# A change to a kernel

A Trainium2 kernel in raw Bass. Each change is traced through the code before it is run; then its result is given, and at the end why.

## The inputs

From the reference program:

~~~python
kernel_name = 'mk_xattn_ffn_d2_seqx_r8_806e46'
~~~

The reference program's inputs, by name, type and shape:

~~~text
x: float32 [4, 256, 256]
itok_BxS_13_99985: int32 [4, 256]
ctx_2048: float32 [4, 256, 256]
mask_BxS2_bk0: bool [4, 256]
L0_ffn_gate_w: float32 [32, 256]
L0_ffn_w11: float32 [32, 128, 256]
L0_ffn_w33: float32 [32, 128, 256]
L0_ffn_w22: float32 [32, 256, 128]
L0_ffn_sw1: float32 [256, 256]
L0_ffn_sw2: float32 [256, 256]
L0_ffn_sw3: float32 [256, 256]
L1_ffn_router_w: float32 [256, 8]
L1_ffn_gate_up_w: float32 [8, 256, 256]
L1_ffn_down_w: float32 [8, 128, 256]
L1_ffn_shared_gate_w: float32 [256, 128]
L1_ffn_shared_up_w: float32 [256, 128]
L1_ffn_shared_down_w: float32 [128, 256]
~~~

## The kernel

This version passes the check below. Parts that the changes do not touch are left out, as marked.

~~~python
from contextlib import ExitStack
import concourse.bass as bass
from concourse import mybir
P = 128
F32 = mybir.dt.float32
F32R = mybir.dt.float32r
I32 = mybir.dt.int32
U32 = mybir.dt.uint32
U8 = mybir.dt.uint8
ALU = mybir.AluOpType
ACT = mybir.ActivationFunctionType
AX_X = mybir.AxisListType.X
EPS = 1e-5
VOCAB = 12500
ROUTE_SCALE = 2.5
GROUPS, TOP_GROUPS, TOP_K0, TOP_K1 = 8, 4, 6, 2
MASKED = 1e30
def block_kernel(nc, x_in, tok_in, ctx_in, ctxT_in, mask_in, gate0_in, w0_in, gate1_in, w1_in, out):
    B, S, D = x_in.shape
    T = B * S
    NT = T // P
    HW = T // 2
    TH = NT // 2
    NP = NT // 2
    C = D // P
    NEX, M = ctx_in.shape[:2]
    FC = M // P
    NA = NEX * FC
    U = [w0_in.shape[0], w1_in.shape[0]]
    E = [gate0_in.shape[2], gate1_in.shape[2]]
    SH = [U[0] - E[0], U[1] - E[1]]
    BK = [1, 3]
    GU = 4 * P
    WC = GU + D
# ... lines 35 to 39 left out
    with ExitStack() as stack:
        def sb(name, shape, dt=F32):
            return stack.enter_context(nc.sbuf_tensor(name, shape, dt))
        def sem(name):
            return stack.enter_context(nc.semaphore(name))
        ps = stack.enter_context(nc.psum_tensor("ps", [P, 8, HW], F32))
# ... lines 46 to 49 left out
        def y_bank(c, h):
            return ps[:, 4 + 2 * c + h, :]
# ... lines 52 to 55 left out
        hT = sb("hT", [P, C, T])
# ... lines 57 to 69 left out
        ctxT_hi = sb("ctxT_hi", [P, NEX, C, M], F32R)
        ctxT_lo = sb("ctxT_lo", [P, NEX, C, M], F32R)
# ... lines 72 to 76 left out
        w_hi = sb("w_hi", [P, 2, WC], F32R)
        w_lo = sb("w_lo", [P, 2, WC], F32R)
# ... lines 79 to 83 left out
        act_hi = sb("act_hi", [P, 2, 2, HW], F32R)
        act_lo = sb("act_lo", [P, 2, 2, HW], F32R)
        gate = [sb(f"gate{l}", [P, C, E[l]]) for l in range(2)]
        iota_i = sb("iota_i", [P, E[0]], I32)
        iota_f = sb("iota_f", [P, E[0]])
        scores = sb("scores", [P, NT, E[0]])
        gmax = sb("gmax", [P, NT, GROUPS])
        top_v = sb("top_v", [P, NT, 8])
        top_i = sb("top_i", [P, NT, 8], U32)
        top_f = sb("top_f", [P, NT, 8])
        g_eq = sb("g_eq", [P, NT, GROUPS, TOP_GROUPS])
        g_in = sb("g_in", [P, NT, GROUPS])
        s_in = sb("s_in", [P, NT, E[0]])
        s_cand = sb("s_cand", [P, NT, E[0]])
        w_sum = sb("w_sum", [P, NT])
        w_rec = sb("w_rec", [P, NT])
        at_least = sb("at_least", [P, NT, E[0]])
        tied = sb("tied", [P, NT, E[0]])
        behind = sb("behind", [P, NT, E[0]])
        ctok = [sb(f"ctok{l}", [P, NT, 32]) for l in range(2)]
        ctrn = [sb(f"ctrn{l}", [P, NT, 32]) for l in range(2)]
# ... lines 105 to 120 left out
        ctxT_loaded = [sem(f"ctxT_loaded{e}") for e in range(NEX)]
        ctx_loaded, tok_loaded = sem("ctx_loaded"), sem("tok_loaded")
        mask_loaded, gates_loaded = sem("mask_loaded"), sem("gates_loaded")
        ident_ready, iota_ready, mask_ready = sem("ident_ready"), sem("iota_ready"), sem("mask_ready")
# ... lines 125 to 138 left out
        lo_done = [sem(f"hT_lo_done{k}") for k in range(4)]
        hT_done = [sem(f"hT_done{k}") for k in range(4)]
# ... lines 141 to 144 left out
        act_done = [sem(f"act_done{j}") for j in range(3)]
        act_hi_done = [sem(f"act_hi_done{j}") for j in range(3)]
        act_lo_done = [sem(f"act_lo_done{j}") for j in range(3)]
        down_done = [sem(f"down_done{j}") for j in range(3)]
# ... lines 149 to 152 left out
        wgu_lo = [sem(f"wgu_lo{l}") for l in range(2)]
        wdn_hi = [sem(f"wdn_hi{l}") for l in range(2)]
        wdn_lo = [sem(f"wdn_lo{l}") for l in range(2)]
# ... lines 156 to 162 stand in the diff
        e_done, eT_done, eT_copied, pv_done = sem("e_done"), sem("eT_done"), sem("eT_copied"), sem("pv_done")
        rec_done, escale_done = sem("rec_done"), sem("escale_done")
        stored = sem("stored")
        x_v = x_in.rearrange("b s d -> (b s) d").rearrange("(t p) d -> p t d", p=P)
        out_v = out.rearrange("b s d -> (b s) d").rearrange("(t p) d -> p t d", p=P)
        UNIT_FIRST = [(0, 0), (0, 1), (1, 0), (1, 1)]
# ... lines 169 to 177 stand in the diff
            def load_x(p):
                sp.dma_start(x[:, 2 * p:2 * p + 2, :], x_v[:, 2 * p:2 * p + 2, :]).then_inc(x_loaded[p], 16)
            def load_ctxT(e):
                sp.dma_start(ctxT_sb[:, e, :, :], ctxT_in[e].rearrange("(c p) m -> p c m", p=P))\
                  .then_inc(ctxT_loaded[e], 16)
            def load_w(l, n, s):
                sp.dma_start(w_raw[:, s, :], W[l][n, :, :]).then_inc(w_loaded[l][s], 16)
            def load_w_again(l, n, s):
                sp.wait_ge(wgu_lo[l], n - 1)
                sp.wait_ge(wdn_lo[l], n - 1)
                load_w(l, n, s)
            def load_c_row(l, n, s):
                rows = cT_dram[l].rearrange("(q e) x -> e q x", q=4)
                sp.dma_start(coef[:, s, :, :], rows[n - SH[l], :, :].partition_broadcast(P))\
                  .then_inc(c_loaded[l][s], 16)
            def load_c(l, n, s):
# ... lines 194 to 200 stand in the diff
            load_x(1)
            load_ctxT(0)
            load_x(2)
            load_x(3)
            sp.dma_start(tok[:, :], tok_in.partition_broadcast(P)).then_inc(tok_loaded, 16)
            for e in range(1, NEX):
# ... lines 207 to 209 left out
            sp.dma_start(gate[0][:, :, :], gate0_in).then_inc(gates_loaded, 16)
            sp.dma_start(gate[1][:, :, :], gate1_in).then_inc(gates_loaded, 16)
            sp.dma_start(ctx_sb[:, :, :, :], ctx_in.rearrange("b (c p) d -> p b c d", p=P)).then_inc(ctx_loaded, 16)
            sp.dma_start(mask_w[:, :, :], mask_in.partition_broadcast(P)).then_inc(mask_loaded, 16)
# ... lines 214 to 222 left out
            sp.wait_ge(wgu_lo[0], U[0])
            sp.wait_ge(wdn_lo[0], U[0])
# ... lines 225 to 228 left out
            sp.wait_ge(act_done[1], 2 * U[0])
# ... lines 230 to 235 left out
            for p in range(NP):
                sp.wait_ge(x_new[4], p + 1)
                sp.dma_start(out_v[:, 2 * p:2 * p + 2, :], x[:, 2 * p:2 * p + 2, :]).then_inc(stored, 16)
            sp.wait_ge(stored, 16 * NP)
        @block.gpsimd
        def _(pool):
# ... lines 242 to 244 left out
            pool.affine_select(out=ident[:, :], in_=ident[:, :], compare_op=ALU.not_equal, fill=1.0,
                               base=0, pattern=[[-1, P]], channel_multiplier=1).then_inc(ident_ready, 1)
            pool.iota(iota_i[:, :], pattern=[[1, E[0]]], base=0, channel_multiplier=0).then_inc(iota_ready, 1)
            pool.wait_ge(neghalf_ready, 1)
            def inverse_std(k, p):
                r = slice(2 * p, 2 * p + 2)
                pool.wait_ge(mv_done[k], 2 * p + 2)
                pool.tensor_scalar(veps[:, r], meanvar[:, r, 1], EPS, None, ALU.add).then_inc(ve_done[k], 1)
                pool.wait_ge(ve_done[k], p + 1)
                pool.tensor_tensor(rstd[:, r], veps[:, r], neghalf[:, :], ALU.pow).then_inc(rs_done[k], 1)
                pool.wait_ge(rs_done[k], p + 1)
# ... lines 256 to 289 stand in the diff
                            inverse_std(k, p)
        @block.scalar
        def _(a):
            def round_gate_up(l, q, s, reuse=True):
                a.wait_ge(w_loaded[l][s], 16 * q + 16)
                if reuse:
                    a.wait_ge(gu_done[l + 1], 4 * q + 2 * s - 2)
                a.activation(w_hi[:, s, 0:GU], w_raw[:, s, 0:GU], ACT.Copy).then_inc(wgu_hi[l], 1)
            def round_down(l, q, s, reuse=True):
# ... lines 299 to 306 stand in the diff
                t = 2 * p + 1
                a.wait_ge(sh_done[k], p + 1)
                a.activation(hn[:, t, :], x[:, t, :], ACT.Identity, bias=shift[:, t:t + 1],
                             scale=rstd[:, t:t + 1]).then_inc(h_odd[k], 1)
            def turned_hi(k, h):
                a.wait_ge(h_turned[k], h + 1)
                for c in range(C):
                    a.activation(hT_hi[:, c, half(h)], y_bank(c, h), ACT.Copy).then_inc(hi_done[k], 1)
            def turned_whole(k, h):
                a.wait_ge(h_turned[k], h + 1)
                for c in range(C):
# ... lines 318 to 323 stand in the diff
            def silu(j, g, b, src, fresh=False):
                if not fresh:
                    a.wait_ge(act_done[j], g - 1)
                a.activation(sil[:, b, :], src, ACT.Silu).then_inc(sil_done[j], 1)
            def silu_gate(j, g, b, fresh=False):
                a.wait_ge(gate_done[j], g + 1)
                silu(j, g, b, gate_bank(b), fresh)
# ... lines 331 to 333 left out
            def round_act(j, g, b, n, s, h, reuse=True):
                a.wait_ge(act_done[j], g + 1)
                if reuse:
                    a.wait_ge(down_done[j], 2 * n + h - 3)
                a.activation(act_hi[:, s, h, :], act[:, b, :], ACT.Copy).then_inc(act_hi_done[j], 1)
            def step(l, q, s):
# ... lines 340 to 342 left out
                for h in range(2):
                    if l == 1:
                        silu_gated(2 * n + h, h)
                    else:
                        silu_gate(1, 2 * n + h, h)
                for h in range(2):
                    round_act(l + 1, 2 * n + h, h, n, s, h)
            def tail(l):
                j, k, N = l + 1, BK[l] + 1, U[l]
                g0 = 2 * N - 4
                round_gate_up(l, (N - 1) // 2, (N - 1) % 2)
                round_down(l, (N - 2) // 2, N % 2)
                groups = last_groups(N)
                for first in (0, 2):
                    for g, n, h in groups[first:first + 2]:
                        if l == 1:
                            silu_gated(g, g % 2)
                        else:
# ... lines 361 to 367 stand in the diff
                                norm_odd(k, 0)
                    if first == 0:
                        for g, n, h in groups[0:2]:
                            round_act(j, g, g % 2, n, n % 2, h)
                        round_down(l, (N - 1) // 2, (N - 1) % 2)
# ... lines 373 to 379 stand in the diff
            a.wait_ge(neghalf_ready, 1)
            a.activation(warm[:, :], neghalf[:, :], ACT.Silu)
            norm_odd(0, 0)
            round_ctxT(0)
# ... lines 384 to 386 left out
            norm_odd(0, 3)
            turned_hi(0, 1)
# ... lines 389 to 428 stand in the diff
                    step(0, q, s)
            tail(0)
            for i in range(NT + 2):
# ... lines 432 to 438 left out
                if i >= 1 and i - 1 < NT:
                    t = i - 1
                    a.wait_ge(eT_done, t + 1)
                    a.activation(exT[:, t, :, :], ps[:, 2 + t % 2, 0:M].rearrange("p (c q) -> p c q", c=FC),
                                 ACT.Copy).then_inc(eT_copied, 1)
# ... lines 444 to 456 left out
            a.wait_ge(logits_done[1], 1)
            a.activation(scores[:, :, 0:E[1]], y_bank(1, 0)[:, 0:NT * E[1]].rearrange("p (t e) -> p t e", e=E[1]),
                         ACT.Copy).then_inc(scores_done[1], 1)
            round_act(2, 0, 0, 0, 0, 0, False)
            a.wait_ge(route[1], NT)
            a.activation(probs[:, :, :], top_v[:, :, 0:TOP_K1], ACT.Sigmoid).then_inc(probs_done, 1)
# ... lines 463 to 476 left out
        def _(v):
# ... lines 478 to 498 left out
            def turned_lo(k, h):
                for c in range(C):
                    v.wait_ge(hi_done[k], 2 * h + c + 1)
                    v.tensor_tensor(hT_lo[:, c, half(h)], y_bank(c, h) if k == 0 else hT[:, c, half(h)],
                                    hT_hi[:, c, half(h)].bitcast(F32),
                                    ALU.subtract).then_inc(lo_done[k], 1)
            def rest_gate_up(l, n, s):
                v.wait_ge(wgu_hi[l], n + 1)
                v.tensor_tensor(w_lo[:, s, 0:GU], w_raw[:, s, 0:GU], w_hi[:, s, 0:GU].bitcast(F32),
                                ALU.subtract).then_inc(wgu_lo[l], 1)
            def rest_down(l, n, s):
                v.wait_ge(wdn_hi[l], n + 1)
                v.tensor_tensor(w_lo[:, s, GU:WC], w_raw[:, s, GU:WC], w_hi[:, s, GU:WC].bitcast(F32),
                                ALU.subtract).then_inc(wdn_lo[l], 1)
            def plain(j, g, b, fresh=False):
                v.wait_ge(sil_done[j], g + 1)
                v.wait_ge(gu_done[j], g + 1)
                if not fresh:
                    v.wait_ge(act_lo_done[j], g - 1)
                v.tensor_tensor(act[:, b, :], sil[:, b, :], up_bank(b), ALU.mult).then_inc(act_done[j], 1)
# ... lines 519 to 536 left out
            def routed(l, groups):
# ... lines 538 to 559 left out
            def tail(l):
                k, N = BK[l] + 1, U[l]
# ... lines 562 to 574 left out
            def rest_ctxT(e):
                v.wait_ge(ctx_hi_done, e + 1)
                v.tensor_tensor(ctxT_lo[:, e, :, :], ctxT_sb[:, e, :, :], ctxT_hi[:, e, :, :].bitcast(F32),
                                ALU.subtract).then_inc(ctx_lo_done, 1)
# ... lines 579 to 585 left out
            turned_lo(0, 0)
# ... lines 587 to 589 left out
            for h in range(2):
                v.tensor_scalar(ge1[:, half(h)], tok[:, half(h)], float(PER_EXPERT), None, ALU.is_ge)\
                 .then_inc(ge_done, 1)
                if h == 1:
                    turned_lo(0, 1)
                v.wait_ge(ge_done, 3 * h + 1)
                v.scalar_tensor_tensor(ge2[:, half(h)], tok[:, half(h)], float(2 * PER_EXPERT), ge1[:, half(h)],
                                       ALU.is_ge, ALU.add).then_inc(ge_done, 1)
                v.wait_ge(ge_done, 3 * h + 2)
# ... lines 599 to 702 stand in the diff
            v.tensor_scalar(mask_big[:, :, :], mask_f[:, :, :], -1.0, -MASKED, ALU.add, ALU.mult).then_inc(mask_ready, 1)
            v.tensor_reduce(valid[:, :], mask_f[:, :, :], AX_X, ALU.max).then_inc(mask_ready, 1)
            v.wait_ge(mask_ready, 3)
            with v.Fori(1, U[0] // 2 - 1) as q:
# ... lines 707 to 711 left out
            for i in range(NT + 4):
                if i < NT:
                    b = i // 2
                    v.wait_ge(s_done, i + 1)
                    v.scalar_tensor_tensor(sc1[:, i, :], ps[:, i % 2, 0:M], -float(D) ** -0.5, mask_f[:, b, :],
                                           ALU.mult, ALU.mult).then_inc(sc1_done, 1)
# ... lines 718 to 731 left out
                if i >= 3 and i - 3 < NT:
                    t = i - 3
                    p = t // 2
                    if t % 2 == 0:
                        v.wait_ge(e_done, t + 2)
                        v.reciprocal(erec[:, t:t + 2], esum[:, t:t + 2]).then_inc(rec_done, 1)
# ... lines 738 to 761 left out
            four = [P, NT, E[1], TOP_K1]
# ... lines 763 to 787 left out
        def _(pe):
            def split_product(dst, w_h, w_l, m_h, m_l, start, stop):
                pe.matmul(dst, w_h, m_h, start=start, stop=False)
                pe.matmul(dst, w_h, m_l, start=False, stop=False)
                return pe.matmul(dst, w_l, m_h, start=False, stop=stop)
            def turn_sums(k, h):
                pe.wait_ge(y_evac[k], 2 * h + 2)
                for t in range(TH * h, TH * h + TH):
                    p = t // 2
                    for c in range(C):
                        at = D * (t % 2) + P * c
                        mm = pe.transpose(y_bank(p % 2, h)[:, at:at + P], yT[:, c, P * t:P * t + P], ident[:, :])
                    if t % 2 == 1:
                        mm.then_inc(y_turned[k], 1)
            def turn_norm(k, h):
                if k in (1, 2):
                    pe.wait_ge(x_new[k], 2 * h + 2)
                elif k == 3:
                    pe.wait_ge(x_new[3], TH * h + TH)
                for t in range(TH * h, TH * h + TH):
                    if t % 2 == 0:
                        pe.wait_ge(h_even[k], t // 2 + 1)
                    else:
                        pe.wait_ge(h_odd[k], t // 2 + 1)
                    for c in range(C):
# ... lines 813 to 824 stand in the diff
                                           hT_lo[:, c, half(h)], c == 0, c == C - 1)
                    if o == 0:
                        mm.then_inc(gate_done[l + 1], 1)
                mm.then_inc(gu_done[l + 1], 1)
            def unit_up(l, n, s, before="routed"):
# ... lines 830 to 846 stand in the diff
                groups = last_groups(N)
                def up(i):
                    g, n, h = groups[i]
                    gate_up(l, g, g % 2, n % 2, h)
                def down_last(i):
                    g, n, h = groups[i]
                    s = n % 2
                    down(j, g, s, h, w_hi[:, s, GU:WC], w_lo[:, s, GU:WC], last=(n == N - 1))
                pe.wait_ge(wgu_lo[l], N)
                up(0)
                up(1)
                unit_down(l, N - 3, (N - 3) % 2)
                up(2)
                pe.wait_ge(wdn_lo[l], N - 1)
                down_last(0)
                pe.wait_ge(wdn_lo[l], N)
                down_last(1)
                up(3)
                turn_sums(k, 0)
                down_last(2)
                if k < 4:
# ... lines 868 to 888 stand in the diff
                for c in range(C):
                    w = slice(P * f, P * f + P)
# ... lines 891 to 939 stand in the diff
                for s in range(2):
                    unit_up(0, 2 * q + s, s)
                    unit_down(0, 2 * q - 1 + s, 1 - s)
            tail(0)
            pe.wait_ge(ctx_loaded, 16)
            def score(t):
                pe.wait_ge(hT_done[2], 2 * (t // TH) + 2)
                if t >= 2:
                    pe.wait_ge(sc1_done, t - 1)
                for c in range(C):
                    mm = pe.matmul(ps[:, t % 2, 0:M], hT[:, c, P * t:P * t + P], ctxT_sb[:, t // 2, c, :],
                                   start=(c == 0), stop=(c == C - 1))
                mm.then_inc(s_done, 1)
            def turn_exp(t):
# ... lines 954 to 956 left out
                for c in range(FC):
                    mm = pe.transpose(ps[:, 2 + t % 2, P * c:P * c + P], ex[:, t, P * c:P * c + P], ident[:, :])
                mm.then_inc(eT_done, 1)
            def readout(t):
                pe.wait_ge(eT_copied, t + 1)
                if t % TH == 0:
                    pe.wait_ge(hT_done[2], 2 * (t // TH) + 2)
                if t % TH >= 2:
                    pe.wait_ge(x_new[3], t - 1)
                for c in range(FC):
                    mm = pe.matmul(y_bank(t % 2, t // TH)[:, 0:D], exT[:, t, c, :], ctx_sb[:, t // 2, c, :],
                                   start=(c == 0), stop=(c == FC - 1))
                mm.then_inc(pv_done, 1)
            score(0)
            score(1)
            for t in range(2, NT + 3):
# ... lines 973 to 976 left out
                if t == 2:
                    turn_norm(2, 1)
                if t >= 3:
                    readout(t - 3)
                if t == NT:
                    turn_norm(3, 0)
            pe.wait_ge(wgu_lo[1], 1)
# ... lines 984 to 993 stand in the diff
            with pe.Fori(1, (U[1] - 2) // 2) as q:
                for s in range(2):
                    unit_up(1, 2 * q + s, s)
                    unit_down(1, 2 * q - 1 + s, 1 - s)
            unit_up(1, U[1] - 3, 0)
            unit_down(1, U[1] - 4, 1)
            tail(1)
def kernel(x, itok_BxS_13_99985, ctx_2048, mask_BxS2_bk0, L0_ffn_gate_w, L0_ffn_w11, L0_ffn_w33, L0_ffn_w22,
# ... lines 1002 to 1009 left out
    def units(gate, up, down):
# ... lines 1011 to 1049 left out
~~~

## The check

Each version is built for the chip and then run in the instruction-level simulator with its race detector on. The run must end, and the outputs must be finite and agree with the reference within bounds. A version can fail by a data race, a semaphore race, a deadlock, NaN or inf, wrong values, a read of memory that it has not written, or a refusal by the build. The simulator fills memory that was never written with NaN and refuses most reads of bytes that still belong to an earlier tile. The race detector takes semaphore waits and drains, with what follows from them, as order. Queue order serves between TensorE's matmuls and transposes, except in the row-tile case below; on another engine it does not order a compute instruction's write after an earlier compute instruction's read, whatever the distance. It also counts as data races, when nothing orders them, two engines on one PSUM bank and 32-partition quadrant, reads included; two matmuls from different row tiles of one tiling mode into one bank and quadrant; and two Pool instructions in which different Q7 cores both read or both write the same 16 partitions, the cores being counted from each operand's start partition. A wait on an engine's compute instruction covers its earlier compute instructions. Most reads of SBUF or PSUM bytes last written under another tensor's name are refused, padding included.

## Change 1, to the kernel above

~~~diff
--- before.py
+++ after.py
@@ -156,7 +156,7 @@
         logits_done = [sem(f"logits_done{l}") for l in range(2)]
         scores_done = [sem(f"scores_done{l}") for l in range(2)]
         route = [sem(f"route_step{l}") for l in range(2)]
-        probs_done = sem("probs_done")
+        probs_done, iota_done = sem("probs_done"), sem("iota_f_done")
         ctrn_done = [sem(f"ctrn_done{l}") for l in range(2)]
         c_stored = [sem(f"c_stored{l}") for l in range(2)]
         s_done, sc1_done, sc2_done = sem("s_done"), sem("sc1_done"), sem("sc2_done")
@@ -169,9 +169,6 @@
         HALF_FIRST = [(0, 0), (1, 0), (0, 1), (1, 1)]
         def last_groups(n_units):
             return [(2 * n_units - 4 + i, n_units - 2 + u, h) for i, (u, h) in enumerate(HALF_FIRST)]
-        a_groups = [(i, u, h) for i, (u, h) in enumerate(HALF_FIRST)]
-        a_groups += [(2 * n + h, n, h) for n in range(2, NA - 2) for h in range(2)]
-        a_groups += last_groups(NA)
         block = stack.enter_context(nc.Block())
         @block.sync
         def _(sp):
@@ -194,7 +191,7 @@
                 sp.wait_ge(act_done[l + 1], 2 * n - 2)
                 load_c_row(l, n, s)
             def store_c(l):
-                sp.wait_ge(ctrn_done[l], 1)
+                sp.wait_ge(ctrn_done[l], 2 - l)
                 sp.dma_start(cT_dram[l], ctrn[l][:, :, :].rearrange("p t j -> p (t j)")).then_inc(c_stored[l], 16)
                 sp.wait_ge(c_stored[l], 16)
             load_x(0)
@@ -256,34 +253,42 @@
                 t = 2 * p + 1
                 pool.tensor_scalar(shift[:, t:t + 1], meanvar[:, t, 0:1], rstd[:, t:t + 1], -1.0,
                                    ALU.mult, ALU.mult).then_inc(sh_done[k], 1)
-            def split_act(j, g, b, n, s, h, reuse):
+            def split_act(j, g, b, s, h, read):
                 pool.wait_ge(act_hi_done[j], g + 1)
-                if reuse:
-                    pool.wait_ge(down_done[j], 2 * n + h - 3)
+                if read is not None:
+                    pool.wait_ge(down_done[j], read)
                 pool.tensor_tensor(act_lo[:, s, h, :], act[:, b, :], act_hi[:, s, h, :].bitcast(F32),
                                    ALU.subtract).then_inc(act_lo_done[j], 1)
+            def split_a(g):
+                split_act(0, g, g % 2, g // 2 % 2, g % 2, g - 3 if g >= 4 else None)
             for p in range(NP):
                 inverse_std(0, p)
-            for g, n, h in a_groups[:-1]:
-                split_act(0, g, g % 2, n, n % 2, h, n >= 2)
+            for g in range(NA + 5):
+                split_a(g)
             inverse_std(1, 0)
             inverse_std(1, 1)
-            split_act(0, 2 * NA - 1, 1, NA - 1, 1, 1, True)
+            for g in range(NA + 5, 2 * NA):
+                split_a(g)
             inverse_std(1, 2)
+            split_act(1, 0, 0, 0, 0, None)
             inverse_std(1, 3)
+            split_act(1, 1, 1, 1, 0, None)
+            split_act(1, 2, 0, 0, 1, None)
+            split_act(1, 3, 1, 1, 1, None)
             for l in range(2):
                 j = l + 1
-                for g, (n, h) in enumerate(UNIT_FIRST if l else HALF_FIRST):
-                    split_act(j, g, g % 2, n, n, h, False)
+                if l == 1:
+                    for g, (n, h) in enumerate(UNIT_FIRST):
+                        split_act(j, g, h, n, h, None)
                 with pool.Fori(1, (U[l] - 2) // 2) as q:
                     for s in range(2):
                         for h in range(2):
-                            split_act(j, 4 * q + 2 * s + h, h, 2 * q + s, s, h, True)
+                            split_act(j, 4 * q + 2 * s + h, h, s, h, 4 * q + 2 * s + h - 3)
                 if l == 1:
-                    split_act(j, 2 * U[l] - 6, 0, U[l] - 3, 0, 0, True)
-                    split_act(j, 2 * U[l] - 5, 1, U[l] - 3, 0, 1, True)
+                    split_act(j, 2 * U[l] - 6, 0, 0, 0, 2 * U[l] - 9)
+                    split_act(j, 2 * U[l] - 5, 1, 0, 1, 2 * U[l] - 8)
                 for g, n, h in last_groups(U[l]):
-                    split_act(j, g, g % 2, n, n % 2, h, True)
+                    split_act(j, g, g % 2, n % 2, h, 2 * n + h - 3)
                 if l == 0:
                     for k in (2, 3):
                         for p in range(NP):
@@ -299,8 +304,8 @@
                 if reuse:
                     a.wait_ge(down_done[l + 1], 4 * q + 2 * s - 2)
                 a.activation(w_hi[:, s, GU:WC], w_raw[:, s, GU:WC], ACT.Copy).then_inc(wdn_hi[l], 1)
-            def evac_y(k, j, units, h):
-                a.wait_ge(down_done[j], 2 * units - 2 + 2 * h)
+            def evac_y(k, j, downs, h):
+                a.wait_ge(down_done[j], downs)
                 for c in range(C):
                     a.activation(yT[:, c, half(h)], y_bank(c, h), ACT.Copy).then_inc(y_evac[k], 1)
             def norm_odd(k, p):
@@ -318,6 +323,8 @@
                     a.activation(hT[:, c, half(h)], y_bank(c, h), ACT.Copy).then_inc(hT_done[k], 1)
             def turned_both(k, h):
                 turned_whole(k, h)
+                rounded(k, h)
+            def rounded(k, h):
                 for c in range(C):
                     a.wait_ge(hT_done[k], 2 * h + c + 1)
                     a.activation(hT_hi[:, c, half(h)], hT[:, c, half(h)], ACT.Copy).then_inc(hi_done[k], 1)
@@ -361,7 +368,7 @@
                             silu_gate(j, g, g % 2)
                         if g == g0 + 2:
                             round_act(j, g, 0, n, n % 2, h)
-                            evac_y(k, j, N, 0)
+                            evac_y(k, j, 2 * N - 2, 0)
                         elif g == g0 + 3:
                             round_act(j, g, 1, n, n % 2, h)
                             if k < 4:
@@ -373,7 +380,7 @@
                 if k < 4:
                     norm_odd(k, 1)
                     turned_whole(k, 0)
-                evac_y(k, j, N, 1)
+                evac_y(k, j, 2 * N, 1)
             def round_ctxT(e):
                 a.wait_ge(ctxT_loaded[e], 16)
                 a.activation(ctxT_hi[:, e, :, :], ctxT_sb[:, e, :, :], ACT.Copy).then_inc(ctx_hi_done, 1)
@@ -389,40 +396,56 @@
             def silu_a(g):
                 a.wait_ge(gu_done[0], g + 1)
                 silu(0, g, g % 2, ps[:, g % 4, :], fresh=(g < 2))
-            for g in range(0, 2 * NA - 2, 2):
+            def round_a(g):
+                a.wait_ge(act_done[0], g + 1)
+                if g >= 4:
+                    a.wait_ge(down_done[0], g - 3)
+                a.activation(act_hi[:, g // 2 % 2, g % 2, :], act[:, g % 2, :], ACT.Copy).then_inc(act_hi_done[0], 1)
+            def sigmoid_scores(h):
+                a.wait_ge(logits_done[0], h + 1)
+                a.activation(scores[:, TH * h:TH * h + TH, :],
+                             y_bank(1, h)[:, 0:TH * E[0]].rearrange("p (t e) -> p t e", e=E[0]),
+                             ACT.Sigmoid).then_inc(scores_done[0], 1)
+            for g in range(NA + 4):
                 silu_a(g)
-                silu_a(g + 1)
-                if g % 4 == 0 and g // 4 + 1 < NEX:
-                    round_ctxT(g // 4 + 1)
-                for i, n, h in a_groups[g:g + 2]:
-                    round_act(0, i, i % 2, n, n % 2, h, n >= 2)
-            round_gate_up(0, 0, 0, False)
-            round_down(0, 0, 0, False)
-            round_gate_up(0, 0, 1, False)
-            silu_a(2 * NA - 2)
-            silu_a(2 * NA - 1)
+                if g % 2 == 0 and g // 2 + 1 < NEX:
+                    round_ctxT(g // 2 + 1)
+                if g >= 1:
+                    round_a(g - 1)
+                if g == 6:
+                    round_gate_up(0, 0, 0, False)
+                    round_down(0, 0, 0, False)
+                if g == 8:
+                    round_gate_up(0, 0, 1, False)
+                    round_down(0, 0, 1, False)
+            round_a(NA + 3)
             evac_y(1, 0, NA, 0)
-            round_act(0, 2 * NA - 2, 0, NA - 2, 0, 1)
-            round_act(0, 2 * NA - 1, 1, NA - 1, 1, 1)
+            silu_a(NA + 4)
+            round_a(NA + 4)
+            silu_a(NA + 5)
+            round_a(NA + 5)
             norm_odd(1, 0)
             norm_odd(1, 1)
-            evac_y(1, 0, NA, 1)
-            turned_both(1, 0)
+            silu_a(NA + 6)
+            turned_whole(1, 0)
+            round_a(NA + 6)
+            rounded(1, 0)
+            silu_a(NA + 7)
+            round_a(NA + 7)
+            sigmoid_scores(0)
+            evac_y(1, 0, 2 * NA, 1)
+            silu_gate(1, 0, 0, fresh=True)
+            round_act(1, 0, 0, 0, 0, 0, False)
             norm_odd(1, 2)
+            silu_gate(1, 1, 1, fresh=True)
             norm_odd(1, 3)
+            round_act(1, 1, 1, 1, 1, 0, False)
             turned_both(1, 1)
-            silu_gate(1, 0, 0, fresh=True)
-            silu_gate(1, 1, 1, fresh=True)
-            a.wait_ge(logits_done[0], 1)
-            a.activation(scores[:, :, :], y_bank(1, 0)[:, 0:NT * E[0]].rearrange("p (t e) -> p t e", e=E[0]),
-                         ACT.Sigmoid).then_inc(scores_done[0], 1)
-            round_act(1, 0, 0, 0, 0, 0, False)
-            round_act(1, 1, 1, 1, 1, 0, False)
+            sigmoid_scores(1)
             silu_gate(1, 2, 0)
+            round_act(1, 2, 0, 0, 0, 1, False)
             silu_gate(1, 3, 1)
             round_gate_up(0, 1, 0)
-            round_down(0, 0, 1, False)
-            round_act(1, 2, 0, 0, 0, 1, False)
             round_act(1, 3, 1, 1, 1, 1, False)
             with a.Fori(1, U[0] // 2 - 1) as q:
                 for s in range(2):
@@ -599,104 +622,126 @@
                 v.scalar_tensor_tensor(eid[:, half(h)], tok[:, half(h)], float(3 * PER_EXPERT), ge2[:, half(h)],
                                        ALU.is_ge, ALU.add).then_inc(ge_done, 1)
             v.wait_ge(ge_done, 6)
-            def masked(g, n, h):
-                b = g % 2
+            def masked(g):
+                b, n, h = g % 2, g % NA, g // NA
                 times_up(0, g, b, ps[:, g % 4, :])
-                if g % 4 == 1 and g // 4 + 1 < NEX:
-                    rest_ctxT(g // 4 + 1)
                 v.wait_ge(prod_done[0], g + 1)
                 if g >= 2:
                     v.wait_ge(act_lo_done[0], g - 1)
                 v.scalar_tensor_tensor(act[:, b, :], eid[:, half(h)], float(n // FC), prod[:, b, :],
                                        ALU.is_equal, ALU.mult).then_inc(act_done[0], 1)
-            for g, n, h in a_groups[:-2]:
-                masked(g, n, h)
-            rest_gate_up(0, 0, 0)
-            rest_down(0, 0, 0)
-            rest_gate_up(0, 1, 1)
-            masked(*a_groups[-2])
-            masked(*a_groups[-1])
+            STEPS = 8 + 4 * TH + 9
+            K = TOP_K0 - 1
+            three = [P, TH, E[0]]
+            def route_groups(h):
+                r, at = slice(TH * h, TH * h + TH), STEPS * h
+                v.wait_ge(scores_done[0], h + 1)
+                v.tensor_reduce(gmax[:, r, :], scores[:, r, :].rearrange("p t (g j) -> p t g j", g=GROUPS), AX_X,
+                                ALU.max).then_inc(route[0], 1)
+                v.wait_ge(route[0], at + 1)
+                for t in range(TH):
+                    v.max(top_v[:, TH * h + t, :], gmax[:, TH * h + t, :]).then_inc(route[0], 1)
+                for t in range(TH):
+                    v.wait_ge(route[0], at + 2 + t)
+                    v.max_index(top_i[:, TH * h + t, :], top_v[:, TH * h + t, :],
+                                gmax[:, TH * h + t, :]).then_inc(route[0], 1)
+                at += 1 + 2 * TH
+                v.wait_ge(route[0], at)
+                v.tensor_copy(top_f[:, r, :], top_i[:, r, :]).then_inc(route[0], 1)
+                v.wait_ge(route[0], at + 1)
+                four = [P, TH, GROUPS, TOP_GROUPS]
+                v.tensor_tensor(g_eq[:, r, :, :],
+                                iota_f[:, 0:GROUPS].unsqueeze(1).unsqueeze(3).to_broadcast(four),
+                                top_f[:, r, 0:TOP_GROUPS].unsqueeze(2).to_broadcast(four),
+                                ALU.is_equal).then_inc(route[0], 1)
+                v.wait_ge(route[0], at + 2)
+                v.tensor_reduce(g_in[:, r, :], g_eq[:, r, :, :], AX_X, ALU.add).then_inc(route[0], 1)
+                v.wait_ge(route[0], at + 3)
+                four = [P, TH, GROUPS, E[0] // GROUPS]
+                sc_v, si_v, ca_v = (a[:, r, :].rearrange("p t (g j) -> p t g j", g=GROUPS)
+                                    for a in (scores, s_in, s_cand))
+                v.tensor_tensor(si_v, sc_v, g_in[:, r, :].unsqueeze(3).to_broadcast(four),
+                                ALU.mult).then_inc(route[0], 1)
+                v.tensor_scalar(gmax[:, r, :], g_in[:, r, :], -1.0, None, ALU.add).then_inc(route[0], 1)
+                v.wait_ge(route[0], at + 5)
+                v.tensor_tensor(ca_v, si_v, gmax[:, r, :].unsqueeze(3).to_broadcast(four),
+                                ALU.add).then_inc(route[0], 1)
+            def route_experts(h):
+                r, at = slice(TH * h, TH * h + TH), STEPS * h + 2 * TH + 7
+                v.wait_ge(route[0], at)
+                for t in range(TH):
+                    v.max(top_v[:, TH * h + t, :], s_cand[:, TH * h + t, :]).then_inc(route[0], 1)
+                for t in range(TH):
+                    v.wait_ge(route[0], at + 1 + t)
+                    v.max_index(top_i[:, TH * h + t, :], top_v[:, TH * h + t, :],
+                                s_cand[:, TH * h + t, :]).then_inc(route[0], 1)
+                v.tensor_reduce(w_sum[:, r], top_v[:, r, 0:TOP_K0], AX_X, ALU.add).then_inc(route[0], 1)
+                v.tensor_tensor(at_least[:, r, :], s_cand[:, r, :], top_v[:, r, K:K + 1].to_broadcast(three),
+                                ALU.is_ge).then_inc(route[0], 1)
+                v.tensor_tensor(tied[:, r, :], s_cand[:, r, :], top_v[:, r, K:K + 1].to_broadcast(three),
+                                ALU.is_equal).then_inc(route[0], 1)
+            def route_weights(h):
+                r, at = slice(TH * h, TH * h + TH), STEPS * h + 4 * TH + 7
+                v.wait_ge(route[0], at + 1)
+                v.reciprocal(w_rec[:, r], w_sum[:, r]).then_inc(route[0], 1)
+                v.tensor_copy(top_f[:, r, :], top_i[:, r, :]).then_inc(route[0], 1)
+                v.wait_ge(route[0], at + 5)
+                v.tensor_tensor(behind[:, r, :], iota_f[:, :].unsqueeze(1).to_broadcast(three),
+                                top_f[:, r, K:K + 1].to_broadcast(three), ALU.is_gt).then_inc(route[0], 1)
+                v.scalar_tensor_tensor(s_in[:, r, :], scores[:, r, :], ROUTE_SCALE,
+                                       w_rec[:, r].unsqueeze(2).to_broadcast(three), ALU.mult, ALU.mult)\
+                 .then_inc(route[0], 1)
+                v.wait_ge(route[0], at + 7)
+                v.tensor_tensor(tied[:, r, :], tied[:, r, :], behind[:, r, :], ALU.mult).then_inc(route[0], 1)
+                v.wait_ge(route[0], at + 8)
+                v.tensor_tensor(at_least[:, r, :], at_least[:, r, :], tied[:, r, :],
+                                ALU.subtract).then_inc(route[0], 1)
+                v.wait_ge(route[0], at + 9)
+                v.tensor_tensor(ctok[0][:, r, :], at_least[:, r, :], s_in[:, r, :], ALU.mult).then_inc(route[0], 1)
+                v.wait_ge(route[0], at + 10)
+                v.transpose(ctrn[0][:, r, :].rearrange("p t e -> p (t e)"),
+                            ctok[0][:, r, :].rearrange("p t e -> p (t e)")).then_inc(ctrn_done[0], 1)
+            v.wait_ge(iota_ready, 1)
+            v.tensor_copy(iota_f[:, :], iota_i[:, :]).then_inc(iota_done, 1)
+            for g in range(NA + 5):
+                masked(g)
+                if g % 2 == 0 and g // 2 + 1 < NEX:
+                    rest_ctxT(g // 2 + 1)
+                if g == 7:
+                    rest_gate_up(0, 0, 0)
+                    rest_down(0, 0, 0)
+                if g == 9:
+                    rest_gate_up(0, 1, 1)
+                    rest_down(0, 1, 1)
             add_pair(1, 0)
             moments(1, 0)
             add_pair(1, 1)
             moments(1, 1)
+            masked(NA + 5)
             norm_even(1, 0)
             norm_even(1, 1)
+            masked(NA + 6)
+            turned_lo(1, 0)
+            masked(NA + 7)
+            v.wait_ge(iota_done, 1)
+            route_groups(0)
             add_pair(1, 2)
             moments(1, 2)
-            turned_lo(1, 0)
             add_pair(1, 3)
             moments(1, 3)
+            plain(1, 0, 0, fresh=True)
             norm_even(1, 2)
             norm_even(1, 3)
+            plain(1, 1, 1, fresh=True)
+            route_experts(0)
             turned_lo(1, 1)
-            plain(1, 0, 0, fresh=True)
-            plain(1, 1, 1, fresh=True)
-            v.wait_ge(iota_ready, 1)
-            v.tensor_copy(iota_f[:, :], iota_i[:, :]).then_inc(route[0], 1)
-            v.wait_ge(scores_done[0], 1)
-            v.tensor_reduce(gmax[:, :, :], scores[:, :, :].rearrange("p t (g j) -> p t g j", g=GROUPS), AX_X,
-                            ALU.max).then_inc(route[0], 1)
-            v.wait_ge(route[0], 2)
-            for t in range(NT):
-                v.max(top_v[:, t, :], gmax[:, t, :]).then_inc(route[0], 1)
-            for t in range(NT):
-                v.wait_ge(route[0], 3 + t)
-                v.max_index(top_i[:, t, :], top_v[:, t, :], gmax[:, t, :]).then_inc(route[0], 1)
-            v.wait_ge(route[0], 18)
-            v.tensor_copy(top_f[:, :, :], top_i[:, :, :]).then_inc(route[0], 1)
-            v.wait_ge(route[0], 19)
-            four = [P, NT, GROUPS, TOP_GROUPS]
-            v.tensor_tensor(g_eq[:, :, :, :],
-                            iota_f[:, 0:GROUPS].unsqueeze(1).unsqueeze(3).to_broadcast(four),
-                            top_f[:, :, 0:TOP_GROUPS].unsqueeze(2).to_broadcast(four),
-                            ALU.is_equal).then_inc(route[0], 1)
-            v.wait_ge(route[0], 20)
-            v.tensor_reduce(g_in[:, :, :], g_eq[:, :, :, :], AX_X, ALU.add).then_inc(route[0], 1)
-            v.wait_ge(route[0], 21)
-            four = [P, NT, GROUPS, E[0] // GROUPS]
-            sc_v = scores[:, :, :].rearrange("p t (g j) -> p t g j", g=GROUPS)
-            si_v = s_in[:, :, :].rearrange("p t (g j) -> p t g j", g=GROUPS)
-            ca_v = s_cand[:, :, :].rearrange("p t (g j) -> p t g j", g=GROUPS)
-            v.tensor_tensor(si_v, sc_v, g_in[:, :, :].unsqueeze(3).to_broadcast(four), ALU.mult).then_inc(route[0], 1)
-            v.tensor_scalar(gmax[:, :, :], g_in[:, :, :], -1.0, None, ALU.add).then_inc(route[0], 1)
-            v.wait_ge(route[0], 23)
-            v.tensor_tensor(ca_v, si_v, gmax[:, :, :].unsqueeze(3).to_broadcast(four), ALU.add).then_inc(route[0], 1)
+            route_weights(0)
+            route_groups(1)
             plain(1, 2, 0)
+            route_experts(1)
+            plain(1, 3, 1)
+            route_weights(1)
             rest_gate_up(0, 2, 0)
-            v.wait_ge(route[0], 24)
-            for t in range(NT):
-                v.max(top_v[:, t, :], s_cand[:, t, :]).then_inc(route[0], 1)
-            for t in range(NT):
-                v.wait_ge(route[0], 25 + t)
-                v.max_index(top_i[:, t, :], top_v[:, t, :], s_cand[:, t, :]).then_inc(route[0], 1)
-            three = [P, NT, E[0]]
-            K = TOP_K0 - 1
-            v.tensor_reduce(w_sum[:, :], top_v[:, :, 0:TOP_K0], AX_X, ALU.add).then_inc(route[0], 1)
-            v.tensor_tensor(at_least[:, :, :], s_cand[:, :, :], top_v[:, :, K:K + 1].to_broadcast(three),
-                            ALU.is_ge).then_inc(route[0], 1)
-            v.tensor_tensor(tied[:, :, :], s_cand[:, :, :], top_v[:, :, K:K + 1].to_broadcast(three),
-                            ALU.is_equal).then_inc(route[0], 1)
-            v.wait_ge(route[0], 41)
-            v.reciprocal(w_rec[:, :], w_sum[:, :]).then_inc(route[0], 1)
-            v.tensor_copy(top_f[:, :, :], top_i[:, :, :]).then_inc(route[0], 1)
-            v.wait_ge(route[0], 45)
-            v.tensor_tensor(behind[:, :, :], iota_f[:, :].unsqueeze(1).to_broadcast(three),
-                            top_f[:, :, K:K + 1].to_broadcast(three), ALU.is_gt).then_inc(route[0], 1)
-            v.scalar_tensor_tensor(s_in[:, :, :], scores[:, :, :], ROUTE_SCALE,
-                                   w_rec[:, :].unsqueeze(2).to_broadcast(three), ALU.mult, ALU.mult)\
-             .then_inc(route[0], 1)
-            v.wait_ge(route[0], 47)
-            v.tensor_tensor(tied[:, :, :], tied[:, :, :], behind[:, :, :], ALU.mult).then_inc(route[0], 1)
-            v.wait_ge(route[0], 48)
-            v.tensor_tensor(at_least[:, :, :], at_least[:, :, :], tied[:, :, :], ALU.subtract).then_inc(route[0], 1)
-            v.wait_ge(route[0], 49)
-            v.tensor_tensor(ctok[0][:, :, :], at_least[:, :, :], s_in[:, :, :], ALU.mult).then_inc(route[0], 1)
-            v.wait_ge(route[0], 50)
-            v.transpose(ctrn[0][:, :, :].rearrange("p t e -> p (t e)"),
-                        ctok[0][:, :, :].rearrange("p t e -> p (t e)")).then_inc(ctrn_done[0], 1)
-            plain(1, 3, 1)
-            rest_down(0, 1, 1)
             v.wait_ge(mask_loaded, 16)
             v.tensor_copy(mask_f[:, :, :], mask_w[:, :, :].bitcast(U8)).then_inc(mask_ready, 1)
             v.wait_ge(mask_ready, 1)
@@ -813,12 +858,14 @@
                         mm = pe.transpose(y_bank(c, h)[:, P * (t % TH):P * (t % TH) + P],
                                           hn[:, t, P * c:P * c + P], ident[:, :])
                 mm.then_inc(h_turned[k], 1)
-            def gate_up(l, g, b, s, h, before="routed"):
+            def gate_up(l, g, b, s, h, before="routed", between=None):
                 if before == "routed":
                     pe.wait_ge(prod_done[l + 1], g - 1 - 2 * SH[l])
                 elif before == "shared":
                     pe.wait_ge(act_done[l + 1], g - 1)
                 for o, dst in ((0, gate_bank(b)), (2 * P, up_bank(b))):
+                    if o and between:
+                        between()
                     for c in range(C):
                         w = slice(o + P * c, o + P * c + P)
                         mm = split_product(dst, w_hi[:, s, w], w_lo[:, s, w], hT_hi[:, c, half(h)],
@@ -830,17 +877,18 @@
                 pe.wait_ge(wgu_lo[l], n + 1)
                 for h in range(2):
                     gate_up(l, 2 * n + h, h, s, h, before)
-            def down(j, g, s, h, w_h, w_l, first=False, last=False):
+            def down(j, g, s, h, w_h, w_l, first=False, last=False, place=None):
+                place = h if place is None else place
                 pe.wait_ge(act_lo_done[j], g + 1)
                 for c in range(C):
                     w = slice(P * c, P * c + P)
-                    mm = split_product(y_bank(c, h), w_h[:, w], w_l[:, w], act_hi[:, s, h, :], act_lo[:, s, h, :],
+                    mm = split_product(y_bank(c, h), w_h[:, w], w_l[:, w], act_hi[:, s, place, :], act_lo[:, s, place, :],
                                        first, last)
                 mm.then_inc(down_done[j], 1)
-            def unit_down(l, n, s, groups=None, first=False):
+            def unit_down(l, n, s, first=False):
                 pe.wait_ge(wdn_lo[l], n + 1)
                 for h in range(2):
-                    down(l + 1, 2 * n + h if groups is None else groups.index((n, h)), s, h,
+                    down(l + 1, 2 * n + h, s, h,
                          w_hi[:, s, GU:WC], w_lo[:, s, GU:WC], first)
             def tail(l):
                 j, k, N = l + 1, BK[l] + 1, U[l]
@@ -868,21 +916,28 @@
                     turn_norm(k, 0)
                 down_last(3)
                 turn_sums(k, 1)
-            def logits(l, h):
-                pe.wait_ge(hT_done[BK[l]], 2 * h + 2)
+            def logits(h):
+                pe.wait_ge(hT_done[1], 2 * h + 2)
+                for t in range(TH):
+                    for c in range(C):
+                        at = HW * h + P * t
+                        mm = pe.matmul(y_bank(1, h)[:, E[0] * t:E[0] * t + E[0]], hT[:, c, at:at + P],
+                                       gate[0][:, c, :], start=(c == 0), stop=(c == C - 1))
+                mm.then_inc(logits_done[0], 1)
+            def logits1(h):
+                pe.wait_ge(hT_done[3], 2 * h + 2)
                 for t in range(TH * h, TH * h + TH):
                     for c in range(C):
-                        mm = pe.matmul(y_bank(1, 0)[:, E[l] * t:E[l] * t + E[l]], hT[:, c, P * t:P * t + P],
-                                       gate[l][:, c, :], start=(c == 0), stop=(c == C - 1))
+                        mm = pe.matmul(y_bank(1, 0)[:, E[1] * t:E[1] * t + E[1]], hT[:, c, P * t:P * t + P],
+                                       gate[1][:, c, :], start=(c == 0), stop=(c == C - 1))
                 if h == 1:
-                    mm.then_inc(logits_done[l], 1)
-            pe.wait_ge(ident_ready, 1)
-            turn_norm(0, 0)
-            def hidden(g, n, h):
+                    mm.then_inc(logits_done[1], 1)
+            def hidden(g):
+                n, h = g % NA, g // NA
                 e, f = n // FC, n % FC
-                if f == 0:
+                if h == 0 and f == 0:
                     pe.wait_ge(ctx_lo_done, e + 1)
-                if g < 4:
+                if n == 0:
                     pe.wait_ge(lo_done[0], 2 * h + 2)
                 if g >= 4:
                     pe.wait_ge(prod_done[0], g - 3)
@@ -891,49 +946,50 @@
                     mm = split_product(ps[:, g % 4, :], ctxT_hi[:, e, c, w], ctxT_lo[:, e, c, w],
                                        hT_hi[:, c, half(h)], hT_lo[:, c, half(h)], c == 0, c == C - 1)
                 mm.then_inc(gu_done[0], 1)
-            def down_a(n, h):
-                g = [i for i, u, w in a_groups if (u, w) == (n, h)][0]
+            def down_a(g):
+                n, h = g % NA, g // NA
                 e, f = n // FC, n % FC
-                down(0, g, n % 2, h, ctxT_hi[:, e, f, :], ctxT_lo[:, e, f, :], n == 0, n == NA - 1)
-            hidden(0, 0, 0)
-            hidden(1, 1, 0)
+                down(0, g, g // 2 % 2, h, ctxT_hi[:, e, f, :], ctxT_lo[:, e, f, :], n == 0, n == NA - 1,
+                     place=g % 2)
+            def down_0(g, n, h):
+                pe.wait_ge(wdn_lo[0], n + 1)
+                if n == 0:
+                    pe.wait_ge(scores_done[0], h + 1)
+                down(1, g, n, h, w_hi[:, n, GU:WC], w_lo[:, n, GU:WC], n == 0)
+            pe.wait_ge(ident_ready, 1)
+            turn_norm(0, 0)
+            hidden(0)
+            hidden(1)
             turn_norm(0, 1)
-            hidden(2, 0, 1)
-            hidden(3, 1, 1)
-            for n in range(2, NA - 2):
-                for h in range(2):
-                    hidden(2 * n + h, n, h)
-                for h in range(2):
-                    down_a(n - 2, h)
-            hidden(*a_groups[-4])
-            hidden(*a_groups[-3])
-            for n in (NA - 4, NA - 3):
-                for h in range(2):
-                    down_a(n, h)
-            hidden(*a_groups[-2])
-            down_a(NA - 2, 0)
-            down_a(NA - 1, 0)
-            hidden(*a_groups[-1])
-            turn_sums(1, 0)
-            down_a(NA - 2, 1)
-            down_a(NA - 1, 1)
-            turn_sums(1, 1)
-            turn_norm(1, 0)
+            hidden(2)
+            hidden(3)
+            for g in range(2 * NA):
+                if g + 4 < 2 * NA:
+                    hidden(g + 4)
+                if g == NA:
+                    turn_sums(1, 0)
+                if g == NA + 3:
+                    turn_norm(1, 0)
+                down_a(g)
+            pe.wait_ge(gates_loaded, 32)
+            logits(0)
+            pe.wait_ge(wgu_lo[0], 1)
+            pe.wait_ge(lo_done[1], 2)
+            gate_up(0, 0, 0, 0, 0, before=None, between=lambda: turn_sums(1, 1))
             pe.wait_ge(wgu_lo[0], 2)
-            pe.wait_ge(gates_loaded, 32)
-            pe.wait_ge(lo_done[1], 2)
-            gate_up(0, 0, 0, 0, 0, before=None)
-            logits(0, 0)
+            gate_up(0, 1, 1, 1, 0, before=None)
+            down_0(0, 0, 0)
             turn_norm(1, 1)
-            gate_up(0, 1, 1, 1, 0, before=None)
-            logits(0, 1)
+            down_0(1, 1, 0)
+            logits(1)
             pe.wait_ge(lo_done[1], 4)
             gate_up(0, 2, 0, 0, 1, "shared")
             gate_up(0, 3, 1, 1, 1, "shared")
-            pe.wait_ge(scores_done[0], 1)
-            unit_down(0, 0, 0, HALF_FIRST, first=True)
-            unit_up(0, 2, 0, "shared")
-            unit_down(0, 1, 1, HALF_FIRST)
+            down_0(2, 0, 1)
+            pe.wait_ge(wgu_lo[0], 3)
+            gate_up(0, 4, 0, 0, 0, "shared")
+            down_0(3, 1, 1)
+            gate_up(0, 5, 1, 0, 1, "shared")
             unit_up(0, 3, 1)
             unit_down(0, 2, 0)
             with pe.Fori(2, U[0] // 2 - 1) as q:
@@ -984,10 +1040,10 @@
             pe.wait_ge(lo_done[3], 2)
             gate_up(1, 0, 0, 0, 0, before=None)
             turn_norm(3, 1)
-            logits(1, 0)
+            logits1(0)
             pe.wait_ge(lo_done[3], 4)
             gate_up(1, 1, 1, 0, 1, before=None)
-            logits(1, 1)
+            logits1(1)
             unit_up(1, 1, 1, "shared")
             pe.wait_ge(scores_done[1], 1)
             unit_down(1, 0, 0, first=True)
~~~

### Trace

**1. Hunks, in order.**
- `iota_done` semaphore added.
- `a_groups` removed.
- `store_c` waits `ctrn_done[l]` at `2 - l`.
- Pool: `split_act` takes a count, `split_a` is added, and the layer-0 first four splits move in front of the loop.
- ACT: `evac_y` takes a count; `rounded`, `round_a` and `sigmoid_scores` are added; phase A is re-sequenced; both `round_down` calls for units 0 and 1 come early.
- DVE: `masked(g)` uses `n=g%NA, h=g//NA`; routing is split into halves on `route[0]`.
- PE: `between`, `place`, `logits(h)`, `hidden(g)`, `down_a(g)` and `down_0` are added; the opening layer-0 order is new.
- `logits1` is a rename.

**2. Shapes.** The old waits 18, 41 and 50 on `route[0]` give NT=8, so TH=4, HW=512 and NP=4. The y banks are 4 to 7, so C=2 and D=256. `ge1/ge2/eid` give four experts, and the old `g % 4` pacing gives FC=2 and NA=8. Phase A has 16 groups.

**3. Do the `route[0]` counts add up?** `route_groups` gives 1 gmax, 4 max, 4 index, then six more: 15, which is `2*TH+7`. `route_experts` gives 4+4+3, reaching 26. `route_weights` gives 7, reaching 33, which equals STEPS = 8+16+9. Inside weights at=23: 24 is `w_sum`, 28 `top_f`, 30 `s_in`, 31 `tied`, 32 `at_least`, 33 `ctok`. Half 1 starts at 33. Overwrites of `top_v`, `top_i` and `gmax` follow waits covering their readers. `iota_f` is written once and `iota_done` is waited. `ctrn_done[0]` reaches 2 and `[1]` reaches 1, matching `2 - l`. The counts hold.

**4. Phase A slots.** `act_hi` slot is `(g//2%2, g%2)`, i.e. g mod 4. `round_a(g)` waits `down_done[0] >= g-3`, which is `down_a(g-4)`: g=4 waits 1, g=9 waits 6, g=15 waits 12. `split_a` carries the same count. `down_a` reads `g//2%2` with `place=g%2`, the same slot. PSUM bank g%4 is released by `prod_done >= g-3`; `act[:, b]` by `act_lo_done >= g-1`. Closed.

**5. Could `down_a(8)` overwrite `y_bank(c,1)` while `turned_lo(0,1)` reads it?** `hidden(8)`, issued at g=4, waits `lo_done[0] >= 4`, earlier on PE. That closes it. `hidden(0)` does likewise for half 0 with 2. The start flag falls on g=0 and g=8, on different banks, so no zero region is cleared mid-group.

**6. Half-0 evacuation.** `evac_y(1,0,NA,0)` waits 8, and `down_a(7)` is the eighth. PE stops at g=8 in `turn_sums` on `y_evac[1] >= 2`. ACT needs `round_a(11)` first: `hidden(11)` was issued at g=7, `masked(11)` needs `split_a(9)`, which needs `down_done >= 6`. All are already issued. `turn_norm(1,0)` at g=11 needs `norm_odd(1,1)`, behind `round_a(13)`, which needs `down_done >= 10`, met by `down_a(9)`. No cycle.

**7. Does `rounded(1,0)` overwrite `hT_hi` under a reader?** Half 0 is read by hidden 0..7; ACT has passed `gu_done[0] >= 15` in `silu_a(14)`. Half 1 is rewritten only after `silu_gate(1,0,0)`. Covered.

**8. Into layer 0.** `round_act(1,0,...,False)` and `plain(1,0,0,fresh=True)` have no reuse wait. ACT has passed `down_done[0] >= 16` in `evac_y(1,0,2*NA,1)`, and PE had `act_lo_done >= 16` before that. `plain` follows through `sil_done`. Bank 6 for `logits(0)` is free because of `hT_done[1] >= 2`; `down_0` with n=0 waits `scores_done[0] >= h+1` before writing over the logits. `turn_sums(1,1)` sits inside group 0's gate and up, after `logits(0)`, so ACT can reach `evac_y`. No hang is seen.

**9. Down order in layer 0, against the counts of later reuse.** Previously `unit_down(0, 0, 0, HALF_FIRST, first=True)` ran both halves of unit 0 first, so `down_done[1] >= 2` meant unit 0 was finished. Now the order is `down_0(0,0,0)`, `down_0(1,1,0)`, `down_0(2,0,1)`, `down_0(3,1,1)`. The second increment belongs to unit 1, half 0; unit 0 is finished only at 3. The counts used by unit 2 and later therefore need checking.

**10. Act slots.** Unit 2, h=1 (g=5) rewrites `act_hi[:,0,1]` waiting `2*2+1-3 = 2`, although its old reader is the third down. `round_act` also waits `act_done[1] >= 6`, which needs the product of group 5, hence `gate_up(0,5,...)`, queued after `down_0(3,1,1)`. That closes it. Unit 3 waits 3 and 4 for the second and fourth downs, which is enough.

**11. Gate and up weights.** `round_gate_up(0,1,0)` waits `gu_done[1] >= 2` while unit 0's readers are groups 0 and 2. ACT has just passed `silu_gate(1,3,1)`, so `gate_done[1] >= 4`, later on PE than group 2. The Trainium skill says matmuls start and complete in program order. Closed.

**12. Down weights of unit 2.** `round_down(0,1,0)` writes `w_hi[:, 0, GU:WC]` under `a.wait_ge(down_done[l + 1], 4 * q + 2 * s - 2)`, here 2. `down_0(2,0,1)` reads those same columns of slot 0 and gives increment 3. Does another ACT wait cover it? Lines 340-342 of `step` are left out; `tail` rounds the down part of N-2 and N-1, and the opening rounds units 0 and 1, so units 2 to N-3 must be rounded in `step`. The printed remainder of `step` only has silus and `round_act`, so the call stands before them.

Earlier on ACT: `round_act(1,3,...,False)` waits `act_done[1] >= 4`, meaning `plain(1,3,1)`, which needs `gu_done[1] >= 4`, `act_lo_done[1] >= 2`, and routing with `scores_done >= 2`. All are produced by, or depend on, PE work before `down_0(2,0,1)`. `round_gate_up` for unit 3 needs `gu_done >= 4`, again before it. The load of unit 2 needs only `wgu_lo` and `wdn_lo` of unit 0. `gu_done >= 5` would cover it, but nothing on ACT asks for that before the write.

The ACT write and the PE read are thus unordered. `rest_down(0,2,0)`, which waits `wdn_hi`, repeats the hazard on `w_lo`. PE may be held up at `act_lo_done[1] >= 3`, needing Pool's split, while ACT proceeds.

**13. Weighing.** Counts, banks and phase A close; operands keep their engines and memories. The one open place is slot 0's down weights, where the reordered downs make the old count 2 one short. In time the routing work may put the read first, but no wait says so, and a detector that goes by waits should report it. The forecast is a data race on `w_hi` between ACT's rounding of unit 2 and PE's third down of layer 0.

Verdict before the run: it fails with a data race (chance of passing: 8 in 100).

### Result

The version failed with a data race.

~~~text
RaceCondition: Single-core race (core 0)
WRITE(w_hi) without proper synchronization with prior op READ(w_hi) which is PE instruction #318, but this WRITE is only synchronized with PE instructions through #316.
Prior Instruction I-2235 :  PE Matmult out=[dt.float32@ps_set+2560:[[4096, 128], [1, 512]]] in=[dt.float32r@act_lo_set+512:[[2048, 128], [1, 512]], dt.float32r@w_hi_set+512:[[1536, 128], [1, 128]]] start_tensor_calc=False stop_tensor_calc=False tile_size=(128, 128) tile_position=(0, 0) 
Current Instruction I-661 : ACT Activation wait:S[down_done1]>=R[Activation_tmp_658] out=[dt.float32r@w_hi_set+512:[[1536, 128], [1, 256]]] in=[dt.float32@w_raw_set+512:[[1536, 128], [1, 256]], 0, 1, 0] func=ActivationFunctionType.Copy  update:S[wdn_hi0]++1
~~~

## Trying a fix

Step 12 found this: ACT's I-661 is unit 2's rounding into `w_hi` slot 0, offset 512, length 256, and PE's I-2235, instruction #318, is a matmul of `down_0(2, 0, 1)` reading its first 128 columns. The register wait on `down_done1` covers PE only through #316.

~~~diff
--- before.py
+++ after.py
@@ -448,4 +448,5 @@
             round_gate_up(0, 1, 0)
             round_act(1, 3, 1, 1, 1, 1, False)
+            a.wait_ge(down_done[1], 3)
             with a.Fori(1, U[0] // 2 - 1) as q:
                 for s in range(2):
~~~

Count 3 is the third down, so unit 2's rounding follows it. `rest_down` follows through `wdn_hi`, and the rewrites of act slot (0, 1) also gain the order. The third down needs only `round_act(1, 2, ...)`, both score halves and unit 0's weights, all issued before the new wait, so no cycle is seen. Unit 3's count 4 already suffices. The remaining risk is a second fault in the reordered opening or in lines left out. Chance of passing: 88 in 100.

The patched version passed the check.

The pass confirms that count 3 before the loop closes the reported race and hides no second fault from the check; the patched version was not run on a chip. It cures the fault and keeps the new order of downs. ACT's whole first trip now stands behind the third down, so unit 3's gate and up rounding, which writes slot 1, gains an order that it does not need. The try credits the register wait with the bound #316, which is not right. Counted in PE matmuls and transposes, count 2 covers only the second down, which ends at #284. #316 is the last matmul of `gate_up(0, 3, 1, 1, 1, "shared")`, which ACT's earlier waits reach through `gu_done[1]` at 4. The act slot (0, 1), said to gain the order, already had it by step 10. The wait could also stand just ahead of `round_act(1, 3, 1, 1, 1, 1, False)`.

## Why change 1 failed

A write that reuses a slot must be ordered after the slot's last reader on another engine, by its own count or by another wait. Here no other wait on ACT covers the third down, so the count had to. Before the change, `unit_down(0, 0, 0, HALF_FIRST, first=True)` ran both halves of unit 0 first, so 2 sufficed. A chip is exposed too: the Trainium skill's architecture page says engines run in parallel and synchronize only through semaphores, so an early write would corrupt the weights. Whether timing would hide it on a chip was not tested.

The trace in hindsight. Step 12 decided it, and step 13 forecast the pair that the run reported. Steps 3, 4, 10 and 11 hold on recount: `route[0]` totals 15, 26 and 33; phase A waits 1, 6 and 12; the act slots' counts 2, 3 and 4; the gate and up count 2.

Step 12 inferred from left-out lines that `step` calls `round_down` before its silus, and that unit 3's gate rounding waits 4. The message's register wait bears out a call inside the loop. The bound that it reports fits a place before the silus, since `silu_gate` for unit 2 waits for a group that PE runs after the third down. The `rest_down` call for unit 2 is likely left out as well; its `w_lo` hazard was not reported, and the patched version orders it through `wdn_hi`. The pass leaves steps 3 to 11 without a complaint from the simulator.

To carry over. When a change interleaves the order of instructions that raise a shared counter, recompute for each later reuse wait, including those in an untouched loop's first trip, which increment now belongs to the last reader of the reused slot. Where the count falls short of it, look for another wait that orders the write after that reader, as in steps 10 and 11, before calling it a race.
